# Fewer plain fp32 groups per visit, and a slower spread of the row-end work over the layer-1 visits on the tensor, scalar and vector engines

A Trainium2 kernel in raw Bass, reviewed for correctness before it was run.

## The reference

~~~python
import numpy as np
import jax
import jax.numpy as jnp
def _softmax(x, axis=-1):
    return jax.nn.softmax(x, axis=axis)
def _gelu(x):
    return jax.nn.gelu(x, approximate=True)
def _silu(x):
    return jax.nn.silu(x)
def _sigmoid(x):
    return jax.nn.sigmoid(x)
def _layernorm(x, axis=-1, eps=1e-05):
    m = jnp.mean(x, axis=axis, keepdims=True)
    v = jnp.var(x, axis=axis, keepdims=True)
    return (x - m) / jnp.sqrt(v + eps)
def _scatter_add(tgt, idx, src, axis=0):
    return tgt.at[idx].add(src)
def _segment_sum(src, seg, n):
    return jax.ops.segment_sum(src, seg, n)
kernel_name = 'mk_adj_resnorm_d2_adj_r2_3b35c4'
def setup_inputs(seed: int=0):
    np.random.seed(seed)
    _w = jnp.asarray
    def _rec_inputs():
        import jax
        import jax.numpy as jnp
        _gk = jax.random.key(seed)
        x = -6.503e-05 + 0.07158 * jax.random.normal(jax.random.fold_in(_gk, 1), (8192, 128), jnp.float32)
        _a = jax.random.bernoulli(jax.random.fold_in(_gk, 2), 0.000244141, (8192, 8192))
        _a = jnp.logical_or(_a, jnp.eye(8192, dtype=bool))
        _af = _a.astype(jnp.float32)
        _af = _af / jnp.maximum(_af.sum(-1, keepdims=True), 1.0)
        adj = _af
        return (x, adj)
    x, adj = _rec_inputs()
    def _L0_gnn_setup():
        import jax, jax.numpy as jnp
        import numpy as np
        EPS = 1e-05
        MIN_NORM = 1e-15
        def _norm(x):
            return jnp.maximum(jnp.linalg.norm(x, axis=-1, keepdims=True), MIN_NORM)
        def _artanh(x):
            return jnp.arctanh(jnp.clip(x, -1.0 + EPS, 1.0 - EPS))
        def expmap0(u):
            un = _norm(u)
            return jnp.tanh(un) * u / un
        def logmap0(y):
            yn = _norm(y)
            return _artanh(yn) * y / yn
        def mobius_matvec(W, x):
            mx = x @ W
            xn = _norm(x)
            mxn = _norm(mx)
            res = jnp.tanh(mxn / xn * _artanh(xn)) * mx / mxn
            zero = jnp.all(mx == 0.0, axis=-1, keepdims=True)
            return jnp.where(zero, 0.0, res)
        def mobius_scalar_mul(r, x):
            xn = _norm(x)
            return jnp.tanh(r * _artanh(xn)) * x / xn
        def _clamp_abs(x, eps=1e-10):
            return jnp.where(x >= 0.0, jnp.maximum(x, eps), jnp.minimum(x, -eps))
        key = jax.random.key(seed)
        k1, k2, k3 = jax.random.split(key, 3)
        N, D_IN, D_OUT = (4096, 128, 128)
        AVG_DEG = 64.0
        v = 0.1 * jax.random.normal(k1, (N, D_IN), dtype=jnp.float32)
        X = expmap0(v)
        mask = (jax.random.uniform(k2, (N, N)) < AVG_DEG / N).astype(jnp.float32)
        mask = mask + jnp.eye(N, dtype=jnp.float32)
        A_hat = mask / mask.sum(-1, keepdims=True)
        W = jax.random.uniform(k3, (D_IN, D_OUT), dtype=jnp.float32)
        return {'X': X, 'A_hat': A_hat, 'W': W}
    _L0_gnn_all = _L0_gnn_setup()
    _L0_gnn_in = {k: v for k, v in _L0_gnn_all.items() if k in ('W',)}
    del _L0_gnn_all
    def _L1_gnn_setup():
        import jax, jax.numpy as jnp
        import numpy as np
        IN_DIM = 128
        OUT_DIM = 128
        N = 8192
        key = jax.random.key(seed)
        k_x, k_adj, k_w, k_b = jax.random.split(key, 4)
        x = jax.random.normal(k_x, (N, IN_DIM), dtype=jnp.float32)
        adj = jax.random.uniform(k_adj, (N, N), dtype=jnp.float32)
        bound = 1.0 / np.sqrt(2 * IN_DIM)
        W = jax.random.uniform(k_w, (OUT_DIM, 2 * IN_DIM), dtype=jnp.float32, minval=-bound, maxval=bound)
        b = jax.random.uniform(k_b, (OUT_DIM,), dtype=jnp.float32, minval=-bound, maxval=bound)
        return {'x': x, 'adj': adj, 'W': W, 'b': b}
    _L1_gnn_all = _L1_gnn_setup()
    _L1_gnn_in = {k: v for k, v in _L1_gnn_all.items() if k in ('W', 'b')}
    del _L1_gnn_all
    return {'x': x, 'adj': adj, 'L0_gnn_W': _L0_gnn_in['W'], 'L1_gnn_W': _L1_gnn_in['W'], 'L1_gnn_b': _L1_gnn_in['b']}
def reference(x, adj, L0_gnn_W, L1_gnn_W, L1_gnn_b):
    import jax
    import jax.numpy as jnp
    def _L0_gnn_ref(X, A_hat, W):
        import jax, jax.numpy as jnp
        import numpy as np
        EPS = 1e-05
        MIN_NORM = 1e-15
        def _norm(x):
            return jnp.maximum(jnp.linalg.norm(x, axis=-1, keepdims=True), MIN_NORM)
        def _artanh(x):
            return jnp.arctanh(jnp.clip(x, -1.0 + EPS, 1.0 - EPS))
        def expmap0(u):
            un = _norm(u)
            return jnp.tanh(un) * u / un
        def logmap0(y):
            yn = _norm(y)
            return _artanh(yn) * y / yn
        def mobius_matvec(W, x):
            mx = x @ W
            xn = _norm(x)
            mxn = _norm(mx)
            res = jnp.tanh(mxn / xn * _artanh(xn)) * mx / mxn
            zero = jnp.all(mx == 0.0, axis=-1, keepdims=True)
            return jnp.where(zero, 0.0, res)
        def mobius_scalar_mul(r, x):
            xn = _norm(x)
            return jnp.tanh(r * _artanh(xn)) * x / xn
        def _clamp_abs(x, eps=1e-10):
            return jnp.where(x >= 0.0, jnp.maximum(x, eps), jnp.minimum(x, -eps))
        XW = mobius_matvec(W, X)
        sq = jnp.sum(XW * XW, axis=-1, keepdims=True)
        gamma = 2.0 / jnp.maximum(1.0 - sq, EPS)
        nominator = A_hat @ (gamma * XW)
        denominator = _clamp_abs(A_hat @ (gamma - 1.0))
        two_mean = nominator / denominator
        m = mobius_scalar_mul(0.5, two_mean)
        r = A_hat.sum(-1, keepdims=True)
        AXW = mobius_scalar_mul(r, m)
        return expmap0(jax.nn.relu(logmap0(AXW)))
    def _L1_gnn_ref(x, adj, W, b):
        import jax, jax.numpy as jnp
        import numpy as np
        IN_DIM = 128
        OUT_DIM = 128
        N = 8192
        h_N = jnp.matmul(adj, x)
        h_cat = jnp.concatenate([x, h_N], axis=-1)
        out = jnp.maximum(jnp.einsum('nd,od->no', h_cat, W) + b, 0.0)
        return out
    x = _layernorm(x + _L0_gnn_ref(x, adj, L0_gnn_W), axis=-1)
    x = _layernorm(x + _L1_gnn_ref(x, adj, L1_gnn_W, L1_gnn_b), axis=-1)
    return x
_drawn_inputs = setup_inputs
def setup_inputs(seed=0):
    import zlib
    import numpy as np
    out = dict(_drawn_inputs(seed))
    spreads = {}
    factors = {}
    for name, (base, spread) in spreads.items():
        noise = np.random.default_rng([zlib.crc32(name.encode()), seed]).standard_normal(out[name].shape)
        drawn = base * np.exp(spread * noise) if base else spread * noise
        out[name] = jnp.asarray(drawn.astype(out[name].dtype))
    for name, factor in factors.items():
        out[name] = (out[name] * factor).astype(out[name].dtype)
    return out
~~~

## The kernel before

This version passed the check below.

Parts that the change does not touch are left out, as marked.

~~~python
from contextlib import ExitStack
import numpy as np
import concourse.bass as bass
from concourse import mybir
F32 = mybir.dt.float32
F32R = mybir.dt.float32r
BF16 = mybir.dt.bfloat16
ALU = mybir.AluOpType
ACT = mybir.ActivationFunctionType
X_AXIS = mybir.AxisListType.X
P = 128
N = 8192
D = 128
BLOCK = 1024
NB = N // BLOCK
TPB = BLOCK // P
NT = N // P
GT = 2
GROUPS = TPB // GT
BANK = 512
HALVES = BLOCK // BANK
SPLIT_SLOTS = 2
PLAIN = (0, 2)
EXT = 2
QUAD = 32
QUADS = P // QUAD
EPS = 1e-5
MIN_NORM_SQ = 1e-30
DEN_EPS = 1e-10
CLIP = float(np.float32(1.0) - np.float32(EPS))
ATANH_CLIP = float(np.arctanh(np.float64(np.float32(CLIP))))
SERIES_BELOW = 0.25
SERIES = [1.0 / 15, 1.0 / 13, 1.0 / 11, 1.0 / 9, 1.0 / 7, 1.0 / 5, 1.0 / 3]
CHUNK_TILES = BANK // P
CHUNKS = NT // CHUNK_TILES
SLICES = NT // TPB
QUARTERS = 4
def build(nc, adj_t, x, x_t, w0, w1_t, bias, out):
    with ExitStack() as ctx:
        def sb(name, shape, dt=F32):
            return ctx.enter_context(nc.sbuf_tensor(name, shape, dt))
        def ps(name, shape):
            return ctx.enter_context(nc.psum_tensor(name, shape, F32))
        def sem(name):
            return ctx.enter_context(nc.semaphore(name))
        feats = sb("feats", [P, 2, NT, D])
        partial = sb("partial", [P, NB, BLOCK])
# ... lines 48 to 51 left out
        f_lo = sb("f_lo", [P, SPLIT_SLOTS, 2, GT, D], F32R)
        f_plain = sb("f_plain", [P, len(PLAIN), GT, D])
        f_ext = sb("f_ext", [P, SPLIT_SLOTS, GT, QUAD])
        extras = sb("extras", [P, NT, EXT])
# ... lines 56 to 134 left out
        std1_ready = sem("std1_ready")
        y_ready = sem("y_ready")
        y_stored = sem("y_stored")
        y_free = sem("y_free")
# ... lines 139 to 146 left out
        def wide(stat, width=D):
            return stat.unsqueeze(2).to_broadcast([P, stat.shape[1], width])
        def fused(result, a, scalar, b, op_a, op_b):
            return nc.vector.scalar_tensor_tensor(out=result, in0=a, scalar=scalar, in1=b, op0=op_a, op1=op_b)
# ... lines 151 to 180 left out
        def normalize(dve, steps, rows, mean, var, std, t1, tile):
# ... lines 182 to 186 left out
            return last
        def down(top, k):
            return k * -1 + top
        def visit_1a(i, j):
            return i * (2 * NB - 2) + j * 2
        def visit_1b(i, j):
            return i * (2 * NB - 2) + j * 2 + 2 * NB
        def visit_2a(j):
            return j * 2 + 2 * NB * NB
        def visit_2b(u, v):
            return u * (u + 1) + v * 2 + 2 * NB * (NB + 1)
        def acc_0(i):
            return (p_l0, p_misc)[i % 2]
        def acc_2(s):
            return (p_l0, p_l1)[s % 2]
        def by_rows(bank):
# ... lines 203 to 240 left out
        def _(pool):
# ... lines 242 to 263 left out
            def store(rows, s):
                pool.wait_ge(y_ready, s + 1)
                pool.dma_start(y_view[rows], y_out[:]).then_inc(y_stored, 16)
                pool.wait_ge(y_stored, s * 16 + 16)
# ... lines 268 to 281 left out
        def _(pe):
# ... lines 283 to 287 left out
            for c in range(CHUNKS):
# ... lines 289 to 296 left out
                mm.then_inc(mx_ready, 1)
            def products(acc, stationary, moving, start):
                for h in range(HALVES):
                    mm = pe.matmul(acc[:, h * BANK:(h + 1) * BANK], stationary,
                                   moving[:, h * BANK:(h + 1) * BANK],
                                   start=start, stop=False, skip_group_check=True)
                return mm
            def extra_products(g, first):
                for t in range(GT):
                    for h in range(HALVES):
                        rows = (t * HALVES + (h + g) % HALVES) * QUAD
                        mm = pe.matmul(p_ext[rows:rows + QUAD, h * BANK:(h + 1) * BANK], f_ext[:, g % SPLIT_SLOTS, t],
                                       raw[:, g, t, h * BANK:(h + 1) * BANK],
                                       start=first and g < HALVES, stop=False, skip_group_check=True)
                mm.then_inc(ext_taken, 1)
            def visit(n2, layer0, layer1, acc_l0=None, first0=False, first1=False, between=None, acc_l1=p_l1,
                      plain=(), row=None):
                for g in range(GROUPS):
                    if between and g in between:
                        between[g]()
                    s = g % SPLIT_SLOTS
                    group = n2 * (GROUPS // 2) + g
                    if g in plain:
                        pe.wait_ge(f_hi_ready, group + 1)
                        pe.wait_ge(raw_landed[g], n2 * 8 + 16)
                        for t in range(GT):
                            mm = products(acc_l1, f_plain[:, PLAIN.index(g), t], raw[:, g, t],
                                          first1 and g == 0 and t == 0)
                        mm.then_inc(split_slot_free, 1)
                        continue
                    pe.wait_ge(f_ready, group * 2 + 2)
                    for t in range(GT):
                        pe.wait_ge(a_lo_ready, group * GT + (t + 1))
                        start = g == 0 and t == 0
                        hi, lo = a_hi[:, s, t], a_lo[:, s, t]
                        if layer0 and t == GT - 1:
                            if g == 0 and row is not None:
                                pe.wait_ge(ext_copied, row)
                            extra_products(g, first0)
                        if layer0:
                            products(acc_l0, f_hi[:, s, 0, t], hi, first0 and start)
                            products(acc_l0, f_hi[:, s, 0, t], lo, False)
                            mm = products(acc_l0, f_lo[:, s, 0, t], hi, False)
                        if layer1:
                            products(acc_l1, f_hi[:, s, 1, t], hi, first1 and start)
                            products(acc_l1, f_hi[:, s, 1, t], lo, False)
                            mm = products(acc_l1, f_lo[:, s, 1, t], hi, False)
                    mm.then_inc(split_slot_free, 1)
            def close(acc):
                pe.matmul(acc[:, 0:1], zeros[:, 0:P], zeros[:, 0:1], start=False, stop=False,
                          skip_group_check=True).then_inc(sums_ready, 1)
            def turn_rows(i, k):
# ... lines 349 to 357 left out
            def turn(i, k):
                return {1: lambda: (turn_rows(i, k), turn_ext(i))}
            pe.wait_ge(mx_copied, CHUNKS)
            visit(0, True, False, acc_0(0), first0=True)
# ... lines 362 to 364 left out
            def rows_1(i, k):
                if k != 1 or not isinstance(i, int) or i > 1:
                    pe.wait_ge(mean_ready, i - 1)
                visit(visit_1a(i, i), True, False, acc_0(k), first0=True, between=turn(i - 1, k + 1), row=i)
                if not isinstance(i, int) or i + 1 < NB:
                    with pe.Fori(i + 1, NB) as j:
                        visit(visit_1a(i, j), True, False, acc_0(k))
                pe.wait_ge(ext_read, i)
                visit(visit_1b(i, 0), True, True, acc_0(k), first1=True)
                if not isinstance(i, int) or i > 1:
                    with pe.Fori(1, i) as j:
                        visit(visit_1b(i, j), True, True, acc_0(k))
# ... lines 377 to 381 left out
                rows_1(w * 2 + 4, 0)
            rows_1(NB - 1, 1)
            def turn_x1(s):
                pe.wait_ge(x1_staged, s + 1)
                if not isinstance(s, int) or s > 0:
                    pe.wait_ge(x1t_copied, s)
                for t in range(TPB):
                    mm = pe.transpose(p_ext[:, t * P:(t + 1) * P], x_res[:, t], ident[:])
                mm.then_inc(x1t_ready, 1)
            def linear(s):
                if isinstance(s, int) and s == 0:
                    pe.wait_ge(mean_ready, NB)
                else:
                    pe.wait_ge(linear_read, s)
                pe.wait_ge(hn_copied, s + 1)
                pe.wait_ge(x1t_copied, s + 1)
                for t in range(TPB):
                    o = by_rows(p_misc)[:, t]
                    pe.matmul(o, x1_t[:, t * P:(t + 1) * P], w1_sb[:, 0], start=True, stop=False)
                    pe.matmul(o, sums_t[:, t * P:(t + 1) * P], w1_sb[:, 1], start=False, stop=False)
                    mm = pe.matmul(o, ones_row[:], bias_sb[:], start=False, stop=True)
                mm.then_inc(linear_ready, 1)
            pe.wait_ge(mean_ready, NB - 1)
            pe.wait_ge(linear_weights_landed, 32)
            for j in range(3):
                visit(visit_2a(j), False, True, first1=j == 0, plain=PLAIN, acc_l1=acc_2(0),
                      between=turn(NB - 1, NB - 1) if j == 0 else None)
            with pe.Fori(3, NB) as j:
                visit(visit_2a(j), False, True, acc_l1=acc_2(0))
            close(acc_2(0))
            def rows_2(u, odd):
                acc = acc_2(odd + 1)
                if not isinstance(u, int) or u > 0:
                    pe.wait_ge(hn_copied, u)
                else:
                    pe.wait_ge(ext_read, NB)
                visit(visit_2b(u, 0), False, True, first1=True, acc_l1=acc, plain=PLAIN,
                      between={1: lambda: turn_x1(u), GROUPS - 1: lambda: linear(u)})
                if not isinstance(u, int) or u > 0:
                    with pe.Fori(1, u + 1) as v:
                        visit(visit_2b(u, v), False, True, acc_l1=acc)
                close(acc)
            rows_2(0, 0)
            rows_2(1, 1)
            with pe.Fori(1, (NB - 2) // 2) as w:
                rows_2(w * 2, 0)
                rows_2(w * 2 + 1, 1)
            rows_2(NB - 2, 0)
            turn_x1(NB - 1)
            linear(NB - 1)
        @block.scalar
        def _(act):
            per_slice = TPB // CHUNK_TILES
            for c in range(CHUNKS):
                act.wait_ge(mx_ready, c + 1)
                bank = banks[c % len(banks)].rearrange("p (t d) -> p t d", d=D)
                nc.scalar.activation(feats[:, 0, c * CHUNK_TILES:(c + 1) * CHUNK_TILES], bank, ACT.Copy)
                if c >= 2 * per_slice:
                    act.wait_ge(mx_sq_summed, c // per_slice - 1)
                part = c % per_slice * CHUNK_TILES
                nc.scalar.activation((big_a, big_b)[c // per_slice % 2][:, part:part + CHUNK_TILES], bank,
                                     ACT.Square).then_inc(mx_copied, 1)
            act.wait_ge(setup_norms_sq, 1)
            nc.scalar.activation(st0[:, 8:10], st0[:, 0:2], ACT.Sqrt).then_inc(setup_norms, 1)
            act.wait_ge(setup_ratio, 1)
            nc.scalar.activation(st0[:, 2], st0[:, 2], ACT.Ln).then_inc(setup_log, 1)
            act.wait_ge(setup_angle, 1)
            nc.scalar.activation(st0[:, 10], st0[:, 2], ACT.Tanh).then_inc(setup_tanh, 1)
            nc.scalar.activation(st0[:, 11], st0[:, 2], ACT.Exp, scale=-2.0).then_inc(setup_tanh, 1)
            def split(n2, j, g, layer0, layer1, x1_blocks, between, plain):
                s = g % SPLIT_SLOTS
                group = n2 * (GROUPS // 2) + g
                act.wait_ge(split_slot_free, group + 1)
                tiles = bass.ds(j * TPB + g * GT, GT)
                if layer0 and not layer1:
                    act.wait_ge(feats_ready, j + 1)
                    nc.scalar.activation(f_hi[:, s, 0], feats[:, 0, tiles], ACT.Copy).then_inc(f_hi_ready, 1)
                elif g in plain:
                    act.wait_ge(x1_ready, x1_blocks)
                    nc.scalar.activation(f_plain[:, PLAIN.index(g)], feats[:, 1, tiles], ACT.Copy)\
                        .then_inc(f_hi_ready, 1)
                elif layer1 and not layer0:
                    act.wait_ge(x1_ready, x1_blocks)
                    nc.scalar.activation(f_hi[:, s, 1], feats[:, 1, tiles], ACT.Copy).then_inc(f_hi_ready, 1)
                else:
                    act.wait_ge(x1_ready, x1_blocks)
                    nc.scalar.activation(f_hi[:, s], feats[:, :, tiles], ACT.Copy).then_inc(f_hi_ready, 1)
                if g not in plain:
                    act.wait_ge(raw_landed[g], n2 * 8 + 16)
                for t in range(GT):
                    if g not in plain:
                        nc.scalar.activation(a_hi[:, s, t], raw[:, g, t], ACT.Copy)\
                            .then_inc(a_hi_ready, 1 + GT if t == 0 and g - 1 in plain else 1)
                    if g * GT + t in between:
                        between[g * GT + t]()
            def visit(n2, j, layer0, layer1, between=None, x1_blocks=None, plain=()):
                for g in range(GROUPS):
                    split(n2, j, g, layer0, layer1, j + 1 if x1_blocks is None else x1_blocks,
                          between or {}, plain)
            def copy_l0(k):
                def copy(i):
                    act.wait_ge(sums_ready, i + 1)
                    nc.scalar.activation(ext_t[:], p_ext[:], ACT.Copy).then_inc(ext_copied, 1)
                    nc.scalar.activation(sums_t[:], acc_0(k)[:], ACT.Copy).then_inc(l0_copied, 1)
                return copy
            def table(func, result, source, source_ready, result_ready):
                return lambda i: (act.wait_ge(source_ready, i + 1),
                                  nc.scalar.activation(result, source, func).then_inc(result_ready, 1))
            square_mean = table(ACT.Square, big_b[:], big_a[:], mean_ready, mean_squared)
            root_mean = table(ACT.Sqrt, st[:, 4], st[:, 3], mean_norm_sq, mean_norm)
            log_ratio = table(ACT.Ln, st[:, 6], st[:, 6], ratio_ready, log_ready)
            root_relu = table(ACT.Sqrt, st[:, 11], st[:, 10], relu_norm_sq, relu_root)
            tanh_relu = table(ACT.Tanh, st[:, 12], st[:, 11], relu_norm, relu_tanh)
            root_var = table(ACT.Sqrt, st[:, 15], st[:, 14], var0_ready, std0_ready)
            tight = {6: square_mean, 7: root_mean, 8: log_ratio, 10: root_relu, 11: tanh_relu, 13: root_var}
            loose = {6: square_mean, 8: root_mean, 10: log_ratio, 14: root_relu, 16: tanh_relu,
                     19: root_var}
            def part(i, table, k, parity):
                return {h - k * TPB: (lambda f=f: f(i)) for h, f in {1: copy_l0(parity), **table}.items()
                        if h // TPB == k}
            with act.Fori(0, NB) as j:
                visit(visit_1a(0, j), j, True, False)
            for k in range(3):
                visit(visit_1a(1, 1 + k), 1 + k, True, False, part(0, loose, k, 0))
            with act.Fori(4, NB) as j:
                visit(visit_1a(1, j), j, True, False)
            visit(visit_1b(1, 0), 0, True, True)
            def rows_1(i, table, k):
                visit(visit_1a(i, i), i, True, False, part(i - 1, table, 0, k + 1))
                if not isinstance(i, int) or i + 1 < NB:
                    with act.Fori(i + 1, NB) as j:
                        visit(visit_1a(i, j), j, True, False)
                peeled = max(table) // TPB
                for j in range(peeled):
                    visit(visit_1b(i, j), j, True, True, part(i - 1, table, j + 1, k + 1))
                with act.Fori(peeled, i) as j:
                    visit(visit_1b(i, j), j, True, True)
            rows_1(2, tight, 0)
            with act.Fori(0, (NB - 4) // 2) as w:
                rows_1(w * 2 + 3, loose, 1)
                rows_1(w * 2 + 4, loose, 0)
            rows_1(NB - 1, loose, 1)
            def copy_x1t(s):
                act.wait_ge(x1t_ready, s + 1)
                nc.scalar.activation(x1_t[:], p_ext[:], ACT.Copy).then_inc(x1t_copied, 1)
            root_1 = table(ACT.Sqrt, st[:, 18], st[:, 17], var1_ready, std1_ready)
            relu_1 = table(ACT.Relu, big_a[:], by_rows(p_misc), linear_ready, linear_read)
            for k in range(3):
                visit(visit_2a(k), k, False, True, part(NB - 1, loose, k, NB - 1), plain=PLAIN)
            with act.Fori(3, NB) as j:
                visit(visit_2a(j), j, False, True)
            visit(visit_2b(0, 0), NB - 1, False, True, {5: lambda: copy_x1t(0)}, plain=PLAIN)
            with act.Fori(1, NB - 1) as u:
                visit(visit_2b(u, 0), NB - 1, False, True,
                      {0: lambda: relu_1(u - 1), 3: lambda: root_1(u - 1), 5: lambda: copy_x1t(u)},
                      x1_blocks=NB, plain=PLAIN)
                with act.Fori(1, u + 1) as v:
                    visit(visit_2b(u, v), down(NB - 1, v), False, True, x1_blocks=NB)
            relu_1(NB - 2)
            copy_x1t(NB - 1)
            root_1(NB - 2)
            act.wait_ge(y_ready, NB - 1)
            relu_1(NB - 1)
            root_1(NB - 1)
        @block.vector
        def _(dve):
            nc.vector.memset(f_ext[:], 0.0)
            dve.wait_ge(ident_ready, 1)
            nc.vector.tensor_reduce(add_quads[:], ident[:].rearrange("p (q c) -> p c q", q=QUADS)[:, 0:EXT],
                                    X_AXIS, ALU.add).then_inc(add_quads_ready, 1)
            setup = Steps()
            x_norm_sq, mx_norm_sq, ratio, clipped, t1, t2, scale, g1 = (st0[:, c] for c in range(8))
            x_norm, mx_norm, tanh, q = (st0[:, c] for c in range(8, 12))
            for c in range(SLICES):
                tiles = slice(c * TPB, (c + 1) * TPB)
                dve.wait_ge(x_squared, c + 1)
                nc.vector.tensor_reduce(x_norm_sq[:, tiles], (y_out, x_res)[c % 2][:], X_AXIS, ALU.add)\
                    .then_inc(x_sq_summed, 1)
                dve.wait_ge(mx_copied, (c + 1) * TPB // CHUNK_TILES)
                nc.vector.tensor_reduce(mx_norm_sq[:, tiles], (big_a, big_b)[c % 2][:], X_AXIS, ALU.add)\
                    .then_inc(mx_sq_summed, 1)
            dve.wait_ge(x_sq_summed, SLICES)
            dve.wait_ge(mx_sq_summed, SLICES)
            nc.vector.tensor_scalar(st0[:, 0:2], st0[:, 0:2], MIN_NORM_SQ, None, ALU.max).then_inc(setup_norms_sq, 1)
            dve.wait_ge(setup_norms, 1)
            refine_root(dve, setup, st0[:, 0:2], st0[:, 8:10], st0[:, 2:4])
            setup.done(dve, nc.vector.tensor_scalar(clipped, x_norm, CLIP, None, ALU.min))
            artanh(dve, setup, clipped, (ratio, t1), setup_ratio)
            setup.done(dve, nc.vector.reciprocal(g1, x_norm))
# ... lines 571 to 577 left out
            setup.done(dve, nc.vector.tensor_tensor(scale, scale, tanh, ALU.mult))
            setup.done(dve, nc.vector.tensor_scalar(t1, q, 1.0, None, ALU.add))
            setup.done(dve, nc.vector.reciprocal(t1, t1))
            setup.done(dve, fused(q, q, 4.0, t1, ALU.mult, ALU.mult))
            setup.done(dve, nc.vector.tensor_tensor(q, q, t1, ALU.mult))
            gamma = t2
            setup.done(dve, nc.vector.tensor_scalar(q, q, EPS, None, ALU.max))
            setup.done(dve, nc.vector.reciprocal(gamma, q))
            setup.done(dve, fused(scale, gamma, 2.0, scale, ALU.mult, ALU.mult))
# ... lines 587 to 591 left out
            scale_feats(0)
            def split(n2, j, g, layer0, layer1, between, plain):
                s = g % SPLIT_SLOTS
                group = n2 * (GROUPS // 2) + g
                tiles = bass.ds(j * TPB + g * GT, GT)
                if g in plain:
                    for t in range(GT):
                        if g * GT + t in between:
                            between[g * GT + t]()
                    return
                after_plain = g - 1 in plain
                dve.wait_ge(f_hi_ready, group + 1)
                which = slice(0 if layer0 else 1, 2 if layer1 else 1)
                for w in range(which.start, which.stop):
                    low = nc.vector.tensor_tensor(f_lo[:, s, w], feats[:, w, tiles],
                                                  f_hi[:, s, w].bitcast(F32), ALU.subtract)
                    if w == which.start:
                        low.then_inc(f_ready, 1 if layer0 else 4 if after_plain else 2)
                if layer0:
                    nc.vector.tensor_copy(f_ext[:, s, :, 0:EXT], extras[:, tiles]).then_inc(f_ready, 1)
                for t in range(GT):
                    dve.wait_ge(a_hi_ready, group * GT + (t + 1))
                    nc.vector.tensor_tensor(a_lo[:, s, t], raw[:, g, t], a_hi[:, s, t].bitcast(F32),
                                            ALU.subtract)\
                        .then_inc(a_lo_ready, 1 + GT if t == 0 and after_plain else 1)
                    if g * GT + t in between:
                        between[g * GT + t]()
            def visit(n2, j, layer0, layer1, between=None, plain=()):
                for g in range(GROUPS):
                    split(n2, j, g, layer0, layer1, between or {}, plain)
            def copy_partial(i, steps):
                dve.wait_ge(sums_ready, i + 1)
                if isinstance(i, int) and i == 0:
                    nc.vector.memset(partial[:, i], 0.0).then_inc(partial_copied, 1)
                else:
                    nc.vector.tensor_copy(partial[:, i], p_l1[:]).then_inc(partial_copied, 1)
            (den, weight, sign, mean_sq, norm, clipped_0, log, s1, s2, _, relu_sq, relu_root_, tanh_0, mean, var,
             std, mean_1, var_1, std_1, s3) = (st[:, c] for c in range(20))
            def read_ext(i, steps):
                dve.wait_ge(rows_ready, i + 1)
                nc.vector.tensor_copy(ext_rows[:], p_l1[:, 0:TPB * EXT].rearrange("p (t e) -> p t e", e=EXT))\
                    .then_inc(ext_read, 1)
            def two_mean(i, steps, k):
                dve.wait_ge(ext_read, i + 1)
                total = ext_rows[:, :, 0]
                steps.done(dve, nc.vector.tensor_scalar(sign, total, 0.0, None, ALU.is_ge))
                steps.done(dve, nc.vector.tensor_scalar(sign, sign, 2.0, -1.0, ALU.mult, ALU.add))
                steps.done(dve, nc.vector.tensor_tensor(den, total, sign, ALU.mult))
                steps.done(dve, fused(den, den, DEN_EPS, sign, ALU.max, ALU.mult))
                steps.done(dve, nc.vector.reciprocal(den, den))
                nc.vector.tensor_tensor(big_a[:], by_rows(acc_0(k)), wide(den), ALU.mult).then_inc(mean_ready, 1)
            def mean_length(i, steps):
                dve.wait_ge(mean_squared, i + 1)
                steps.done(dve, nc.vector.tensor_reduce(mean_sq, big_b[:], X_AXIS, ALU.add))
                nc.vector.tensor_scalar(mean_sq, mean_sq, MIN_NORM_SQ, None, ALU.max).then_inc(mean_norm_sq, 1)
            def artanh_begin(i, steps):
                dve.wait_ge(mean_norm, i + 1)
                refine_root(dve, steps, mean_sq, norm, s1)
                steps.done(dve, nc.vector.tensor_scalar(clipped_0, norm, CLIP, None, ALU.min))
                artanh(dve, steps, clipped_0, (log, s1), ratio_ready)
            def artanh_weight(i, steps):
                dve.wait_ge(log_ready, i + 1)
                artanh_end(dve, steps, clipped_0, log, s1, s2, log)
# ... lines 655 to 658 left out
                steps.done(dve, nc.vector.tensor_tensor(weight, weight, s1, ALU.mult))
            def relu_length(i, steps):
                steps.done(dve, nc.vector.tensor_tensor(big_a[:], big_a[:], wide(weight), ALU.mult))
                steps.done(dve, nc.vector.scalar_tensor_tensor(out=big_b[:], in0=big_a[:], scalar=0.0, in1=big_a[:],
                                                               op0=ALU.max, op1=ALU.mult))
                steps.done(dve, nc.vector.tensor_reduce(relu_sq, big_b[:], X_AXIS, ALU.add))
                nc.vector.tensor_scalar(relu_sq, relu_sq, MIN_NORM_SQ, None, ALU.max).then_inc(relu_norm_sq, 1)
            def relu_root_end(i, steps):
                dve.wait_ge(relu_root, i + 1)
                steps.done(dve, nc.vector.reciprocal(s1, relu_root_))
                steps.done(dve, fused(s1, s1, 0.5, relu_sq, ALU.mult, ALU.mult))
                fused(relu_root_, relu_root_, 0.5, s1, ALU.mult, ALU.add).then_inc(relu_norm, 1)
            def residual_0(i, steps):
                dve.wait_ge(relu_tanh, i + 1)
                steps.done(dve, nc.vector.reciprocal(s1, relu_root_))
                steps.done(dve, nc.vector.tensor_tensor(tanh_0, tanh_0, s1, ALU.mult))
                steps.done(dve, nc.vector.scalar_tensor_tensor(out=big_a[:], in0=big_a[:], scalar=0.0,
                                                               in1=wide(tanh_0), op0=ALU.max, op1=ALU.mult))
                dve.wait_ge(x_res_landed, 16 * i + 16)
                steps.done(dve, nc.vector.tensor_tensor(big_a[:], big_a[:], x_res[:], ALU.add))
            def moments_0(i, steps):
                moments(dve, steps, big_a[:], mean, var, var0_ready)
            def x1_end(i, steps):
                dve.wait_ge(std0_ready, i + 1)
                normalize(dve, steps, big_a, mean, var, std, s1,
                          lambda t: feats[:, 1, i * TPB + t] if isinstance(i, int) else
                          feats[:, 1, bass.ds(i * TPB + t, 1)].rearrange("p a d -> p (a d)")).then_inc(x1_ready, 1)
            tight = {1: copy_partial, 4: read_ext, 5: two_mean, 6: mean_length, 7: artanh_begin, 8: artanh_weight,
                     9: relu_length, 10: relu_root_end, 11: residual_0, 12: moments_0, 13: x1_end}
            loose = {1: copy_partial, 4: read_ext, 5: two_mean, 7: mean_length, 9: artanh_begin, 11: artanh_weight,
                     13: relu_length, 15: relu_root_end, 17: residual_0, 18: moments_0, 20: x1_end}
            POST_STEPS = 45
            END_STEPS = 9
            def part(i, steps, table, k, parity):
                return {h - k * TPB: (lambda f=f: f(i, steps, parity) if f is two_mean else f(i, steps))
                        for h, f in table.items() if h // TPB == k}
            visit(0, 0, True, False, {t: (lambda j=t + 1: scale_feats(j)) for t in range(NB - 1)})
            with dve.Fori(1, NB) as j:
                visit(visit_1a(0, j), j, True, False)
            def end_1(i):
                return Steps(POST_STEPS * i + setup.n)
            def check(steps, n):
                assert steps.n == n, (steps.n, n)
            steps = end_1(0)
            for k in range(3):
                visit(visit_1a(1, 1 + k), 1 + k, True, False, part(0, steps, loose, k, 0))
            check(steps, POST_STEPS)
            with dve.Fori(4, NB) as j:
                visit(visit_1a(1, j), j, True, False)
            visit(visit_1b(1, 0), 0, True, True)
            def rows_1(i, table, k):
                steps = end_1(i - 1)
                visit(visit_1a(i, i), i, True, False, part(i - 1, steps, table, 0, k + 1))
                if not isinstance(i, int) or i + 1 < NB:
                    with dve.Fori(i + 1, NB) as j:
                        visit(visit_1a(i, j), j, True, False)
                peeled = max(table) // TPB
                for j in range(peeled):
                    visit(visit_1b(i, j), j, True, True, part(i - 1, steps, table, j + 1, k + 1))
                check(steps, POST_STEPS)
                with dve.Fori(peeled, i) as j:
                    visit(visit_1b(i, j), j, True, True)
            rows_1(2, tight, 0)
            with dve.Fori(0, (NB - 4) // 2) as w:
                rows_1(w * 2 + 3, loose, 1)
                rows_1(w * 2 + 4, loose, 0)
            rows_1(NB - 1, loose, 1)
            def add_sums(i, s, acc):
                dve.wait_ge(sums_ready, NB + s + 1)
                nc.vector.tensor_tensor(sums_t[:], acc[:], partial[:, i], ALU.add).then_inc(hn_copied, 1)
            def residual_1(i, s, steps):
                dve.wait_ge(linear_read, s + 1)
                steps.done(dve, nc.vector.tensor_tensor(big_a[:], big_a[:], feats[:, 1, bass.ds(i * TPB, TPB)],
                                                        ALU.add))
            def moments_1(steps):
                moments(dve, steps, big_a[:], mean_1, var_1, var1_ready)
            def y_end(s, steps):
                dve.wait_ge(std1_ready, s + 1)
                dve.wait_ge(y_free, s + 1)
                normalize(dve, steps, big_a, mean_1, var_1, std_1, s3, lambda t: y_out[:, t]).then_inc(y_ready, 1)
            def end_2(s):
                return Steps(END_STEPS * s + (setup.n + POST_STEPS * NB))
            steps = end_1(NB - 1)
            for k in range(3):
                visit(visit_2a(k), k, False, True, part(NB - 1, steps, loose, k, NB - 1), PLAIN)
            check(steps, POST_STEPS)
            with dve.Fori(3, NB) as j:
                visit(visit_2a(j), j, False, True)
            visit(visit_2b(0, 0), NB - 1, False, True, {5: lambda: add_sums(0, 0, acc_2(0))}, PLAIN)
            def end_of(i, s, steps):
                return {1: lambda: residual_1(i, s, steps), 2: lambda: moments_1(steps), 4: lambda: y_end(s, steps)}
            def rows_2(u, odd):
                steps = end_2(u - 1)
                before = NB if isinstance(u, int) and u == 1 else None
                visit(visit_2b(u, 0), NB - 1, False, True,
                      {**end_of(0 if before else down(NB + 1, u), u - 1, steps),
                       5: lambda: add_sums(down(NB, u), u, acc_2(odd))}, PLAIN)
                check(steps, END_STEPS)
                with dve.Fori(1, u + 1) as v:
                    visit(visit_2b(u, v), down(NB - 1, v), False, True)
            rows_2(1, 1)
            with dve.Fori(1, (NB - 2) // 2) as w:
                rows_2(w * 2, 0)
                rows_2(w * 2 + 1, 1)
            rows_2(NB - 2, 0)
            add_sums(1, NB - 1, acc_2(NB - 1))
            for i, s in ((2, NB - 2), (1, NB - 1)):
                steps = end_2(s)
                for f in end_of(i, s, steps).values():
                    f()
                check(steps, END_STEPS)
def kernel(x, adj, L0_gnn_W, L1_gnn_W, L1_gnn_b):
    import concourse.bacc as bacc
    from concourse.bass_utils import run_bass_kernel_spmd
    x, adj, w0, w1, b = (np.asarray(a) for a in (x, adj, L0_gnn_W, L1_gnn_W, L1_gnn_b))
    adj_t = adj.reshape(NB, BLOCK, NB, GROUPS, GT, P).transpose(0, 2, 3, 5, 4, 1)
    arrays = {
        "adj_t": np.ascontiguousarray(adj_t),
        "x": np.ascontiguousarray(x),
        "x_t": np.ascontiguousarray(x.T),
        "w0": np.ascontiguousarray(w0),
        "w1_t": np.ascontiguousarray(w1.T),
        "bias": np.ascontiguousarray(b.reshape(1, D)),
    }
    nc = bacc.Bacc("TRN2", target_bir_lowering=False, num_devices=1)
    ins = [nc.dram_tensor(n, a.shape, F32, kind="ExternalInput").ap() for n, a in arrays.items()]
    out = nc.dram_tensor("out", (N, D), F32, kind="ExternalOutput").ap()
    build(nc, *ins, out)
    r = run_bass_kernel_spmd(nc, [arrays], core_ids=[0])
    return r.results[0]["out"]
~~~

## The change

Only group 2 of a plain visit now skips the hi/lo split, instead of groups 0 and 2. Plain visits become the first five of the first layer-1 row and the second visit of each later row. The end work of layer-0 row 7 is spread over those five visits by new `slow` tables. The last normalisation of each output block but the last two, `y_end`, moves to the second visit of the next row, and the scalar engine waits on `y_ready` before overwriting `big_a`. The aim is to keep the scalar and vector engines from stalling the tensor engine around these steps.

~~~diff
--- before.py
+++ after.py
@@ -19,9 +19,10 @@
 GROUPS = TPB // GT
 BANK = 512
 HALVES = BLOCK // BANK
 SPLIT_SLOTS = 2
-PLAIN = (0, 2)
+PLAIN = (2,)
+SLOW_VISITS = 5
 EXT = 2
 QUAD = 32
 QUADS = P // QUAD
 EPS = 1e-5
@@ -402,24 +403,26 @@
                     mm = pe.matmul(o, ones_row[:], bias_sb[:], start=False, stop=True)
                 mm.then_inc(linear_ready, 1)
             pe.wait_ge(mean_ready, NB - 1)
             pe.wait_ge(linear_weights_landed, 32)
-            for j in range(3):
+            for j in range(SLOW_VISITS):
                 visit(visit_2a(j), False, True, first1=j == 0, plain=PLAIN, acc_l1=acc_2(0),
                       between=turn(NB - 1, NB - 1) if j == 0 else None)
-            with pe.Fori(3, NB) as j:
+            with pe.Fori(SLOW_VISITS, NB) as j:
                 visit(visit_2a(j), False, True, acc_l1=acc_2(0))
             close(acc_2(0))
             def rows_2(u, odd):
                 acc = acc_2(odd + 1)
                 if not isinstance(u, int) or u > 0:
                     pe.wait_ge(hn_copied, u)
                 else:
                     pe.wait_ge(ext_read, NB)
-                visit(visit_2b(u, 0), False, True, first1=True, acc_l1=acc, plain=PLAIN,
+                visit(visit_2b(u, 0), False, True, first1=True, acc_l1=acc,
                       between={1: lambda: turn_x1(u), GROUPS - 1: lambda: linear(u)})
                 if not isinstance(u, int) or u > 0:
-                    with pe.Fori(1, u + 1) as v:
+                    visit(visit_2b(u, 1), False, True, acc_l1=acc, plain=PLAIN)
+                if not isinstance(u, int) or u > 1:
+                    with pe.Fori(2, u + 1) as v:
                         visit(visit_2b(u, v), False, True, acc_l1=acc)
                 close(acc)
             rows_2(0, 0)
             rows_2(1, 1)
@@ -495,8 +498,9 @@
             root_var = table(ACT.Sqrt, st[:, 15], st[:, 14], var0_ready, std0_ready)
             tight = {6: square_mean, 7: root_mean, 8: log_ratio, 10: root_relu, 11: tanh_relu, 13: root_var}
             loose = {6: square_mean, 8: root_mean, 10: log_ratio, 14: root_relu, 16: tanh_relu,
                      19: root_var}
+            slow = {6: square_mean, 10: root_mean, 14: log_ratio, 21: root_relu, 25: tanh_relu, 33: root_var}
             def part(i, table, k, parity):
                 return {h - k * TPB: (lambda f=f: f(i)) for h, f in {1: copy_l0(parity), **table}.items()
                         if h // TPB == k}
             with act.Fori(0, NB) as j:
@@ -525,19 +529,27 @@
                 act.wait_ge(x1t_ready, s + 1)
                 nc.scalar.activation(x1_t[:], p_ext[:], ACT.Copy).then_inc(x1t_copied, 1)
             root_1 = table(ACT.Sqrt, st[:, 18], st[:, 17], var1_ready, std1_ready)
             relu_1 = table(ACT.Relu, big_a[:], by_rows(p_misc), linear_ready, linear_read)
-            for k in range(3):
-                visit(visit_2a(k), k, False, True, part(NB - 1, loose, k, NB - 1), plain=PLAIN)
-            with act.Fori(3, NB) as j:
+            for k in range(SLOW_VISITS):
+                visit(visit_2a(k), k, False, True, part(NB - 1, slow, k, NB - 1), plain=PLAIN)
+            with act.Fori(SLOW_VISITS, NB) as j:
                 visit(visit_2a(j), j, False, True)
-            visit(visit_2b(0, 0), NB - 1, False, True, {5: lambda: copy_x1t(0)}, plain=PLAIN)
-            with act.Fori(1, NB - 1) as u:
+            visit(visit_2b(0, 0), NB - 1, False, True, {5: lambda: copy_x1t(0)})
+            def rows_2(u):
+                def relu_last():
+                    if not isinstance(u, int):
+                        act.wait_ge(y_ready, u - 1)
+                    relu_1(u - 1)
                 visit(visit_2b(u, 0), NB - 1, False, True,
-                      {0: lambda: relu_1(u - 1), 3: lambda: root_1(u - 1), 5: lambda: copy_x1t(u)},
-                      x1_blocks=NB, plain=PLAIN)
-                with act.Fori(1, u + 1) as v:
-                    visit(visit_2b(u, v), down(NB - 1, v), False, True, x1_blocks=NB)
+                      {0: relu_last, 5: lambda: copy_x1t(u), 6: lambda: root_1(u - 1)}, x1_blocks=NB)
+                visit(visit_2b(u, 1), NB - 2, False, True, x1_blocks=NB, plain=PLAIN)
+                if not isinstance(u, int):
+                    with act.Fori(2, u + 1) as v:
+                        visit(visit_2b(u, v), down(NB - 1, v), False, True, x1_blocks=NB)
+            rows_2(1)
+            with act.Fori(2, NB - 1) as u:
+                rows_2(u)
             relu_1(NB - 2)
             copy_x1t(NB - 1)
             root_1(NB - 2)
             act.wait_ge(y_ready, NB - 1)
@@ -686,8 +698,10 @@
             tight = {1: copy_partial, 4: read_ext, 5: two_mean, 6: mean_length, 7: artanh_begin, 8: artanh_weight,
                      9: relu_length, 10: relu_root_end, 11: residual_0, 12: moments_0, 13: x1_end}
             loose = {1: copy_partial, 4: read_ext, 5: two_mean, 7: mean_length, 9: artanh_begin, 11: artanh_weight,
                      13: relu_length, 15: relu_root_end, 17: residual_0, 18: moments_0, 20: x1_end}
+            slow = {1: copy_partial, 4: read_ext, 5: two_mean, 8: mean_length, 12: artanh_begin, 16: artanh_weight,
+                    20: relu_length, 23: relu_root_end, 27: residual_0, 30: moments_0, 36: x1_end}
             POST_STEPS = 45
             END_STEPS = 9
             def part(i, steps, table, k, parity):
                 return {h - k * TPB: (lambda f=f: f(i, steps, parity) if f is two_mean else f(i, steps))
@@ -738,35 +752,36 @@
                 normalize(dve, steps, big_a, mean_1, var_1, std_1, s3, lambda t: y_out[:, t]).then_inc(y_ready, 1)
             def end_2(s):
                 return Steps(END_STEPS * s + (setup.n + POST_STEPS * NB))
             steps = end_1(NB - 1)
-            for k in range(3):
-                visit(visit_2a(k), k, False, True, part(NB - 1, steps, loose, k, NB - 1), PLAIN)
+            for k in range(SLOW_VISITS):
+                visit(visit_2a(k), k, False, True, part(NB - 1, steps, slow, k, NB - 1), PLAIN)
             check(steps, POST_STEPS)
-            with dve.Fori(3, NB) as j:
+            with dve.Fori(SLOW_VISITS, NB) as j:
                 visit(visit_2a(j), j, False, True)
-            visit(visit_2b(0, 0), NB - 1, False, True, {5: lambda: add_sums(0, 0, acc_2(0))}, PLAIN)
-            def end_of(i, s, steps):
-                return {1: lambda: residual_1(i, s, steps), 2: lambda: moments_1(steps), 4: lambda: y_end(s, steps)}
+            visit(visit_2b(0, 0), NB - 1, False, True, {5: lambda: add_sums(0, 0, acc_2(0))})
             def rows_2(u, odd):
                 steps = end_2(u - 1)
-                before = NB if isinstance(u, int) and u == 1 else None
+                i = 0 if isinstance(u, int) and u == 1 else down(NB + 1, u)
                 visit(visit_2b(u, 0), NB - 1, False, True,
-                      {**end_of(0 if before else down(NB + 1, u), u - 1, steps),
-                       5: lambda: add_sums(down(NB, u), u, acc_2(odd))}, PLAIN)
+                      {1: lambda: residual_1(i, u - 1, steps), 3: lambda: moments_1(steps),
+                       5: lambda: add_sums(down(NB, u), u, acc_2(odd))})
+                visit(visit_2b(u, 1), NB - 2, False, True, {4: lambda: y_end(u - 1, steps)}, PLAIN)
                 check(steps, END_STEPS)
-                with dve.Fori(1, u + 1) as v:
-                    visit(visit_2b(u, v), down(NB - 1, v), False, True)
+                if not isinstance(u, int) or u > 1:
+                    with dve.Fori(2, u + 1) as v:
+                        visit(visit_2b(u, v), down(NB - 1, v), False, True)
             rows_2(1, 1)
             with dve.Fori(1, (NB - 2) // 2) as w:
                 rows_2(w * 2, 0)
                 rows_2(w * 2 + 1, 1)
             rows_2(NB - 2, 0)
             add_sums(1, NB - 1, acc_2(NB - 1))
             for i, s in ((2, NB - 2), (1, NB - 1)):
                 steps = end_2(s)
-                for f in end_of(i, s, steps).values():
-                    f()
+                residual_1(i, s, steps)
+                moments_1(steps)
+                y_end(s, steps)
                 check(steps, END_STEPS)
 def kernel(x, adj, L0_gnn_W, L1_gnn_W, L1_gnn_b):
     import concourse.bacc as bacc
     from concourse.bass_utils import run_bass_kernel_spmd
~~~

## The check

The check is the build for the chip, then a run in the instruction-level simulator with its race detector on. The run must end, and the outputs must be finite and agree with the reference within bounds. The ways it can end:

A. it passes
B. a data race: two accesses to the same memory (SBUF, PSUM or DRAM) that nothing orders, a PSUM bank conflict among them
C. a semaphore race: a wait that different increments can meet, or an increment or clear that is not ordered with a wait and can change what the wait sees
D. deadlock or hang: instructions wait on each other for ever, whether the build finds the cycle, the simulator stops, or the run times out
E. NaN or inf turns up in an output or on the way
F. wrong values: finite, but they differ from the reference by more than the check allows
G. a read of memory that was never written or still holds another tile's data, or an access out of bounds
H. the build refuses the kernel: no space, an operand or instruction that the hardware rules do not allow, or a check of the builder such as low-precision accumulation
I. the chip stops the program with an error

## The review, before the run

**Agreement on plain visits.** All three engines must skip the same groups.
- In phase 2a each uses `range(SLOW_VISITS)` with PLAIN, then a loop from 5 to 8 without it.
- In phase 2b each runs `visit_2b(u, 0)` without PLAIN, `visit_2b(u, 1)` with PLAIN for u = 1..6, then v = 2..u.
- Row 0 has one visit, not plain on any engine, and row 1 has no v loop on any engine.
- The literal `NB - 2` equals `down(NB - 1, 1)` = 6.

**Counts with PLAIN = (2,).**
- `f_hi_ready` gets one per group, plain or not.
- `f_ready` gets 2, 2, 0, 4, so PE's wait at g=3 for `group * 2 + 2` is met exactly.
- `a_hi_ready` and `a_lo_ready` stand at 4 after g=1. They then get 3 and 1, matching waits for 7 and 8.
- `split_slot_free` gets one per group.

**`f_plain`, now one slot.** ACT waits `split_slot_free >= group + 1`, which leaves at most the preceding group unfinished. The plain group one visit earlier is four groups back, so its PE read is over.

**PSUM start flags.** Group 0 is now always split, so `first1 and start` opens both banks on the first hi product. `first1 and g == 0` in the plain arm never fires, and is not needed.

**`slow` tables, row 7.** The chain is DVE 5, ACT 6, DVE 8, ACT 10, DVE 12, ACT 14, DVE 16 and 20, ACT 21, DVE 23, ACT 25, DVE 27 and 30, ACT 33, DVE 36.
- Every consumer slot is later than its producer. Reaching an ACT slot needs PE only up to two groups back, and so only earlier DVE slots.
- ACT slot 21 falls in a plain group, but the `between` call there is outside the `g not in plain` test.
- All slots are below 40, so five visits issue all 45 steps. `x1_end` lands in visit 4, and block 7 is first read in visit 7 behind `x1_ready >= 8`.

**`big_a` reuse.** This is the riskiest move. `y_end(u-1)` now follows `add_sums(u)`, so `hn_copied` and `linear_ready` no longer order it before the next ReLU.
- In the loop, `act.wait_ge(y_ready, u - 1)` covers `y_end(u-2)`: u = 2 waits for 1, which is `y_end(0)` in visit (1,1).
- u = 1 has no earlier `y_end`; `x1_end(7)` precedes `add_sums(0)` and therefore `linear(0)`.
- `relu_1(NB - 2)` after the loop has no such wait. `y_end(5)` runs at g=2 of visit (6,1), ahead of DVE's g=3 increment of `f_ready`. PE waits on that, and ACT in visit (6,2) g=1 needs PE to have finished that group. The write is ordered.
- The tail keeps `act.wait_ge(y_ready, NB - 1)` before `relu_1(NB - 1)`.

**`st` columns.** `root_1(u)` waits on `var1_ready` from `moments_1(u)`, which DVE issues after `y_end(u-1)`. So `std_1` is not overwritten early.

**Deadlock.** In visit (u,0), ACT slot 0 feeds DVE 1, DVE 3 feeds ACT 6, and DVE 5 with ACT 5 feeds `linear(u)` before g=3. None needs a later group. The new ACT wait at (u,0) needs DVE at (u-1,1) slot 4, which needs ACT only through g=1 of that visit.

**Least trusted place: the pool engine's order of staging and storing, which is not shown.** `y_end(u-1)` now needs PE past `turn_x1(u)`, hence `x1_staged >= u + 1`. If the pool stored block u-1 before staging block u, it would hang. The old tail already forces staging 7 before store 6, because `copy_x1t(NB - 1)` precedes `root_1(NB - 2)`. A uniform loop therefore has the safe order.

**Raw buffer release** is also hidden. The old version already had PE read `raw` in group 2, so that group's release had to cover PE's read. A rule by group stays valid; one tied to particular visits would not.

**Other checks.** `check(steps, END_STEPS)` still sees the same nine steps in the same order. Row indices 0, then 9-u, are unchanged. The numerics only trade exact fp32 groups and hi/lo groups for one another, both of a kind already used.

Chances: A 86%, B 4%, C 1%, D 5%, E 0.5%, F 1.5%, G 0.5%, H 1%, I 0.5%.

Forecast: A

## The result

The version passed the check.

## An earlier try

An earlier version of this change failed with a data race:

~~~text
RaceCondition: Single-core race (core 0)
WRITE(big_a) without proper synchronization with prior op READ(big_a) which is DVE instruction #1898, but this WRITE is only synchronized with DVE instructions through #1893.
Prior Instruction I-10041 : DVE TensorScalarPtr wait:S[dve_step]>=400 out=[dt.float32@y_out_set:[[1024, 128], [1, 128]]] in=[dt.float32@big_a_set:[[1024, 128], [1, 128]], dt.float32@st_set+128:[[160, 128], [1, 1]], dt.float32@st_set+152:[[160, 128], [1, 1]]] op0=AluOpType.subtract reverse0=False op1=AluOpType.mult reverse1=False apply_transpose=False is_tensor_scalar_addr=False is_scalar_tensor_tensor=False is_tensor_tensor_scan=False negate_second_output=False 
Current Instruction I-6362 : ACT Activation wait:S[linear_ready]>=R[Activation_Activation___fori_6337_i_snap_6340] out=[dt.float32@big_a_set:[[1024, 128], [1, 1024]]] in=[dt.float32@p_misc_set:[[1024, 128], [1, 1024]], 0, 1, 0] func=ActivationFunctionType.Relu  update:S[linear_read]++1
~~~

From that version to this one:

~~~diff
--- before.py
+++ after.py
@@ -530,20 +530,24 @@
                 nc.scalar.activation(x1_t[:], p_ext[:], ACT.Copy).then_inc(x1t_copied, 1)
             root_1 = table(ACT.Sqrt, st[:, 18], st[:, 17], var1_ready, std1_ready)
             relu_1 = table(ACT.Relu, big_a[:], by_rows(p_misc), linear_ready, linear_read)
             for k in range(SLOW_VISITS):
                 visit(visit_2a(k), k, False, True, part(NB - 1, slow, k, NB - 1), plain=PLAIN)
             with act.Fori(SLOW_VISITS, NB) as j:
                 visit(visit_2a(j), j, False, True)
             visit(visit_2b(0, 0), NB - 1, False, True, {5: lambda: copy_x1t(0)})
             def rows_2(u):
+                def relu_last():
+                    if not isinstance(u, int):
+                        act.wait_ge(y_ready, u - 1)
+                    relu_1(u - 1)
                 visit(visit_2b(u, 0), NB - 1, False, True,
-                      {0: lambda: relu_1(u - 1), 5: lambda: copy_x1t(u), 6: lambda: root_1(u - 1)}, x1_blocks=NB)
+                      {0: relu_last, 5: lambda: copy_x1t(u), 6: lambda: root_1(u - 1)}, x1_blocks=NB)
                 visit(visit_2b(u, 1), NB - 2, False, True, x1_blocks=NB, plain=PLAIN)
                 if not isinstance(u, int):
                     with act.Fori(2, u + 1) as v:
                         visit(visit_2b(u, v), down(NB - 1, v), False, True, x1_blocks=NB)
             rows_2(1)
             with act.Fori(2, NB - 1) as u:
                 rows_2(u)
             relu_1(NB - 2)
             copy_x1t(NB - 1)
~~~

## Which parts matter

Each of these was run through the same check:

- the change without its part at lines 406 to 409 (from `for j in range(3):`) of the kernel before: passed the check
- the change without its part at lines 529 to 539 (from `for k in range(3):`) of the kernel before: deadlocked ("DeadlockException: Deadlock detected! / simulate(): machine quiescent with 29 timeline(s) still parked — deadlock: /   core 0 I-10869: parked on SemWait { wait: SyncWait { sync_type: semaphore, id: 135, ant_name: Some("a_lo_ready"), wait_mode: sem_ge_reg, wait_value: None, wait_reg: Some("SP_tmp_242") }, receive_overhead_ns: 0 }")

## Why

The riskiest move puts `y_end(u-1)` after `add_sums(u)` on the vector engine. `y_end` reads `big_a`, and `relu_1(u)` on the scalar engine overwrites it. Before, `y_end(u-1)` stood at slot 4 and `add_sums` at slot 5 of one visit, so `hn_copied` and `linear_ready` carried the order. The move removes that order.

The earlier try decides this place. Its only difference is the missing `act.wait_ge(y_ready, u - 1)`. It failed with a vector read of `big_a` that writes `y_out`, against a scalar Relu that waits only on `linear_ready`.

Counting the orders shows which trip was open.
- For u = 2, `relu_1(1)` runs in visit (2,0) at group 0. There `split_slot_free` asks that PE has finished group 2 of visit (1,1).
- That group is plain, so PE waits only on `f_hi_ready` and `raw_landed`, not on the vector engine. `y_end(0)` runs in the same group and nothing orders it.
- For u of 3 or more, and for `relu_1(NB - 2)` after the loop, a later visit lies between. PE's group 3 waits for `f_ready`, which the vector engine raises after `y_end`, and the scalar engine later needs that group finished.

The wait now closes u = 2. It adds no cycle between the scalar and vector engines: the vector engine reaches that slot with scalar work of groups 0 and 1 of visit (1,1) and `root_1(0)` of visit (1,0), all earlier in scalar code order. `y_end` also waits on `y_free`, which is raised in lines left out.

The second place is the pairing of the `slow` tables. With the scalar part at lines 529 to 539 put back, the run deadlocked. That part also takes back the scalar engine's plain visits and its `y_ready` wait, but by the code the block comes earlier, in visit 1 of the first layer-1 row. The scalar `loose` table has `10: log_ratio`, in visit 1, group 1, after the `a_hi` copy for t = 0 and before the one for t = 1. It waits for `ratio_ready`, passed to `artanh` in `artanh_begin`, which the vector `slow` table places at 12, in group 2. Before slot 12 in its own order, the vector engine waits for `a_hi_ready` of group 1, t = 1. The scalar engine holds that increment behind its wait on `ratio_ready`, so each waits for the other. `a_lo_ready` then stops rising, which fits the one parked wait that is printed. In the shipped tables `log_ratio` is at 14, after 12.

The third place is agreement on plain groups. Within one plain visit the counts close: `f_ready` rises by 2, 2, 0, 4, and `a_lo_ready` by 3 at the first tile of group 3, covering the skipped group.

The same allowance can hide a disagreement. With PE's part at lines 406 to 409 put back, PE takes the split arm for group 2 of visits 3 and 4, while the other two engines take the plain arm. That version passed. By the code, PE's waits are met by group 3's larger increments, and PE multiplies slot 0 again, which still holds group 0. That would replace 512 of the 8192 columns of `adj` in the sums for the first output block. The matrix has about two off-diagonal entries per row, so roughly 128 entries would be lost and about as many counted twice. The check did not notice. Its bounds are not shown, so how far the values moved is not known.

The final code avoids this because all three engines use `SLOW_VISITS`, and `visit_2b(u, 1)` is plain on all three. That rests on reading the code, since the check has been seen to pass without it.

The pool engine's order of staging and storing, and the release of `raw`, stand in lines left out. The passing run shows they are compatible with the new placement. It does not show by which waits.

## On a chip

The pass does not show whether the new spread is faster on a chip; no timing is shown. The Trainium skill's ScalarE page says the activation tables are not exact in fp32 (measured `Exp` is off by up to 165 ULP), and nothing shown says how closely the simulator follows them.

## The review in hindsight

The review was right, and the deciding step was its treatment of `big_a`: "`hn_copied` and `linear_ready` no longer order it before the next ReLU", closed by "u = 2 waits for 1, which is `y_end(0)` in visit (1,1)". That is the pair the code leaves open in the earlier try. Its argument for `relu_1(NB - 2)` also holds, because row 6 has a visit after (6,1).

The slot chain for row 7 was sound too, and the deadlock with the old scalar part, traced in the code, shows that this pairing was a real risk.

One step was right, though the check does not enforce it: "All three engines must skip the same groups." The arithmetic needs this, yet the version with PE's first part put back disagrees in visits 3 and 4 and still passed. The review did not ask what a mismatch would do. In that version the larger increments after a plain group meet PE's waits, so the mismatch showed neither as a hang nor as a race, and the value check let it through. The review ruled a mismatch out by reading, and that reading was needed.

## What to carry to other kernels

When work that reads a shared buffer is moved later in one engine's order, list every semaphore that used to order it before the next writer, and check the shortest trip separately: here only the row with no further visit lost the order. Where two engines hand results back and forth through slot tables, move both tables together and check that no consumer's wait holds back work that its producer's engine needs to reach the producer's slot. Larger increments that stand in for a skipped group can also satisfy an engine that did not skip it, and on sparse data a value check may pass all the same, so compare the skip conditions by reading.
